# A change to a kernel

A Trainium2 kernel in raw Bass. Each change is traced through the code before it is run; then its result is given, and at the end why.

## The inputs

From the reference program:

~~~python
kernel_name = 'mk_metaformer_d2_conv_nhwc512_r4_a82363'
~~~

The reference program's inputs, by name, type and shape:

~~~text
x: float32 [16, 16, 16, 128]
L0_conv_Wq: float32 [128, 64]
L0_conv_bq: float32 [64]
L0_conv_Wk: float32 [128, 64]
L0_conv_bk: float32 [64]
L0_conv_Wv: float32 [128, 64]
L0_conv_bv: float32 [64]
L0_conv_Wr: float32 [64, 128]
L0_conv_br: float32 [128]
L0_ffn_Wg: float32 [128, 8]
L0_ffn_W1: float32 [8, 128, 512]
L0_ffn_b1: float32 [8, 512]
L0_ffn_W2: float32 [8, 512, 128]
L0_ffn_b2: float32 [8, 128]
L1_conv_kernel: float32 [3, 3, 16, 128]
L1_conv_bias: float32 [128]
L1_ffn_W1: float32 [512, 128]
L1_ffn_b1: float32 [512]
L1_ffn_W2: float32 [512, 512]
L1_ffn_b2: float32 [512]
L1_ffn_W3: float32 [128, 512]
L1_ffn_b3: float32 [128]
~~~

## The kernel

This version passes the check below. Parts that the changes do not touch are left out, as marked.

~~~python
from contextlib import ExitStack
import concourse.bass as bass
from concourse import mybir
F32 = mybir.dt.float32
F16 = mybir.dt.float16
BF16 = mybir.dt.bfloat16
ACT = mybir.ActivationFunctionType
ALU = mybir.AluOpType
AX = mybir.AxisListType
B, HW, C = 16, 16, 128
NPOS = HW * HW
TOK = B * NPOS
TILE = 512
IPT = TILE // NPOS
NT = TOK // TILE
PAIRS = NT // 2
QT = TILE // 128
DIM = 64
NE, HID = 8, 512
MC = HID // 128
TAPS = 9
PAD = HW + 2
STEPS = NPOS - 1
DT = 1.0 / STEPS
SUM = 4 * B
FULL = 6 * B
SCALE_V = 2.0 ** 8
SCALE_Y = 2.0 ** 18
SCALE_U = 2.0 ** 16
COEF = (DT / 2, DT, DT / 6)
COEF_OF = (0, 0, 1, 2)
LN_CONV, LN_TOK = 1e-6, 1e-5
GROUPS = NT * NE
SPG = 2
# ... lines 35 to 43 stand in the diff
S_STAT = S_TAIL + 1
S_CONV = S_STAT + 2 * NT
S_OUT = S_CONV + 2 * B
CONV_START = 4
CONV_PER_SLOT = (2, 2, 3, 3, 2, 2, 3, 2, 2, 2, 2, 2)
OGB = 4
OG = B // OGB
S_PLAIN = S_OUT + OG
# ... lines 52 to 54 left out
def build(nc, scores, x, wkq, wv, wr, bkq, bv, br, wg, w1, b1, w2, b2, ck, cb, r1, r2, r3, r3n, rb1, rb2, rb3, ident,
          iota, sel_e, out):
    ctx = ExitStack()
    with ctx:
        def sb(name, shape, dt=F32):
            return ctx.enter_context(nc.sbuf_tensor(name, shape, dt))
        def sem(name):
            return ctx.enter_context(nc.semaphore(name))
        X = sb("X", [128, TOK])
        N = sb("N", [128, TOK])
        ONES = sb("ONES", [128, 128])
        ID = sb("ID", [128, 128])
        D4 = sb("D4", [128, 4, TILE])
        SQ4 = sb("SQ4", [128, 4, TILE])
# ... lines 69 to 75 left out
        KQ = D
        V = sb("V", [DIM, 2, TILE])
# ... lines 78 to 96 left out
        W1HL, W2HL = sb("W1HL", [128, 2 * NE * HID], F16), sb("W2HL", [128, 2 * NE * HID], F16)
# ... lines 98 to 100 left out
        B1 = sb("B1", [128, NE * MC])
        B2 = sb("B2", [128, NE])
        B1E, B2E = sb("B1E", [128, MC]), sb("B2E", [128, 1])
# ... lines 104 to 108 left out
        G16 = G[:, 0:2048].bitcast(F16).rearrange("p (h m n) -> p h m n", h=2, m=MC)
# ... lines 110 to 115 left out
        NHL = sb("NHL", [128, TOK])
        W1F = NHL[:, :]
        NH = NHL[:, 0:TOK // 2].bitcast(F16)
        NL = NHL[:, TOK // 2:TOK].bitcast(F16)
# ... lines 120 to 122 left out
        NPF, NPH, NPL = (a.rearrange("p (y x) -> p y x", y=PAD) for a in
                         (G[:, 0:PADDED], G[:, PADDED:3 * PADDED // 2].bitcast(F16),
                          G[:, 3 * PADDED // 2:2 * PADDED].bitcast(F16)))
        CKH, CKL = sb("CKH", [128, TAPS * 128], F16), sb("CKL", [128, TAPS * 128], F16)
        PNH, PNL = sb("PNH", [128, PT], F16), sb("PNL", [128, PT], F16)
# ... lines 128 to 130 left out
        PGH = SQ[:, 0, :].bitcast(F16)[:, 0:2 * MC * PT].rearrange("p (a n) -> p a n", a=2)
        PGL = SQ[:, 1, :].bitcast(F16)[:, 0:2 * MC * PT].rearrange("p (a n) -> p a n", a=2)
        PACC = SD[:, 0, :].rearrange("p (e n) -> p e n", e=NE)
        PMO = sb("PMO", [128, PT])
        RH2, RL2 = sb("RH2", [128, MC, MC, 128], F16), sb("RL2", [128, MC, MC, 128], F16)
        RH3, RL3 = sb("RH3", [128, MC, 128], F16), sb("RL3", [128, MC, 128], F16)
        RHU = sb("RHU", [128, 3, MC, MC, 128], F16)
        RLU = sb("RLU", [128, 3, MC, MC, 128], F16)
        IDU, IDV = sb("IDU", [128, 128], BF16), sb("IDV", [128, 128], BF16)
        RB1, RB2 = sb("RB1", [128, MC]), sb("RB2", [128, MC])
        RB3, RB3D = sb("RB3", [128, 1]), sb("RB3D", [128, 1])
        G0 = sb("G0", [128, MC])
        CW = sb("CW", [128, MC, B])
        CI = sb("CI", [128, 4, MC, 2, B], F16)
# ... lines 145 to 150 stand in the diff
        Y = sb("Y", [128, B])
        YB = sb("YB", [128, B])
        UNSCALE = sb("UNSCALE", [128, B])
        HA, HB = sb("HA", [128, MC, 2, B], F16), sb("HB", [128, MC, 2, B], F16)
        HSS = sb("HSS", [128, MC, 2, B], F16)
        XIN = N[:, :].rearrange("p (t q c) -> p t q c", t=NT, q=QT)
        YS = N[:, :].rearrange("p (b s) -> p b s", b=B)
# ... lines 158 to 164 stand in the diff
        x_tr, x_c = sem("x_tr"), sem("x_c")
        ln_mean, ln_dev, ln_sq, ln_var, ln_log, ln_sd, ln_out = (
            sem("ln_" + k) for k in ("mean", "dev", "sq", "var", "log", "sd", "out"))
        at_pk, at_pv, at_kq, at_v, at_mk, at_mv, at_exp = (sem("at_" + k) for k in ("pk", "pv", "kq", "v", "mk", "mv", "exp"))
        at_tr, at_tk, at_prod, at_rp, at_gd, at_gds = (sem("at_" + k) for k in ("tr", "tk", "prod", "rp", "gd", "gds"))
        at_o, at_ot, at_y, at_x = (sem("at_" + k) for k in ("o", "ot", "y", "x"))
        g_l, g_v, g_e, g_ss, g_st, g_stc, g_sc = (sem("g_" + k) for k in ("l", "v", "e", "ss", "st", "stc", "sc"))
        pm_n, pm_s, pm_h, pm_g, pm_hi, pm_lo, pm_w, pm_e, pm_x, pm_ln, cv_p = (
            sem("pm_" + k) for k in ("n", "s", "h", "g", "hi", "lo", "w", "e", "x", "ln", "conv"))
        n_hi, n_lo, st_out, sc_in = (sem(k) for k in ("n_hi", "n_lo", "st_out", "sc_in"))
        mo_h, mo_hi, mo_f, mo_lo, mo_acc, mo_y, mo_x = (sem("mo_" + k) for k in ("h", "hi", "f", "lo", "acc", "y", "x"))
        b1e, b2e = sem("b1e"), sem("b2e")
        st_mean, st_dev, st_sq, st_var = (sem("st_" + k) for k in ("mean", "dev", "sq", "var"))
        cn_v, cn_s, cn_f, cn_h, cn_l, np_zero = (sem(k) for k in ("cn_v", "cn_s", "cn_f", "cn_h", "cn_l", "np_zero"))
        cv_p2, cv_y, cv_x = sem("cv_p2"), sem("cv_y"), sem("cv_x")
# ... lines 180 to 186 stand in the diff
            return bass.ts(2 * i + par, TILE)
        SMALL = [(WKQ[:, :], wkq), (WV[:, :], wv), (WR[:, :], wr), (BKQ[:, :], bkq),
                 (BV[:, :], bv), (BR[:, :], br), (WG[:, :], wg), (B1[:, :], b1), (B2[:, :], b2),
                 (CB[:, :], cb), (IOTA[:, :], iota), (SELE[:, :, :], sel_e)]
        ODE = [(RB1[:, :], rb1), (RB2[:, :], rb2), (RB3[:, :], rb3), (R1K[:, :], r1), (R2F, r2), (R3F, r3), (R3N, r3n)]
        flat_w, quarters = "p e m n -> p (e m n)", "p (q n) -> p q n"
        def quarter(q):
            parts = [(W1H.rearrange(flat_w), W1L.rearrange(flat_w), W1F, SCALE_M),
                     (W2H.rearrange(flat_w), W2L.rearrange(flat_w), W2F, SCALE_M),
                     (RH2[:].rearrange(flat_w), RL2[:].rearrange(flat_w), R2F, SCALE_V),
                     (RH3[:].rearrange("p m n -> p (m n)"), RL3[:].rearrange("p m n -> p (m n)"), R3F, DT / 6 * SCALE_Y),
                     (CKH[:, :], CKL[:, :], CK[:, :, :].rearrange("p t n -> p (t n)"), SCALE_C)]
            return [(*(a.rearrange(quarters, q=4)[:, bass.ds(q, 1)] for a in p[:3]), p[3]) for p in parts]
        def fused_quarter(q):
            return [(*(a[:, c, bass.ds(q, 1)].rearrange("p k m n -> p k (m n)") for a in (RHU, RLU)),
                     W13F[:, bass.ds(q, 1)], SCALE_U * COEF[c]) for c in range(3)]
# ... lines 203 to 209 left out
        def count(s, j, layer, h):
            return 16 * s + 4 * j + 2 * layer + h + 1
# ... lines 212 to 220 left out
        def moe_round(step, expert, i, late=True):
            def beside(slot):
                if late:
# ... lines 224 to 227 left out
        def moe_tail(step, expert):
            step(S_TAIL, False, lambda slot: expert(GROUPS - 1, slot + SLOTS))
        @block.sync
        def _(sp):
            sp.dma_start(ID[:, :], ident).then_inc(id_in, 16)
            for t in range(NT):
                sp.dma_start(XIN[:, t], x[t * TILE:(t + 1) * TILE, :].rearrange("(q p) c -> p q c", p=128)).then_inc(x_in[t], 16)
            for dst, src in SMALL:
                sp.dma_start(dst, src).then_inc(w_in, 16)
            for dst, src in ODE:
                sp.dma_start(dst, src).then_inc(rk_in, 16)
# ... lines 239 to 260 left out
        def _(gp):
            nc.gpsimd.memset(CK[:, :, :], 0.0).then_inc(ck_zero, 1)
            g = nc.gpsimd
            gp.wait_ge(rk_in, 16 * len(ODE))
            gp.wait_ge(mw_in, 32)
            gp.wait_ge(ck_in, 16 * 8)
            for q in range(4):
                for hi, _lo, src, scale in quarter(q):
                    t = g.tensor_scalar(hi, src, scale, None, ALU.mult)
# ... lines 270 to 281 stand in the diff
            def gelu_low(i, m):
                gp.wait_ge(mo_f, MC * i + m + 1)
                g.tensor_tensor(GL[:, m], GF[:, m % 2], GH[:, m], ALU.subtract).then_inc(mo_lo, 1)
            def add(i):
                gp.wait_ge(mo_y, PIECES * (i + 1))
                tok = bass.ts(i // NE if isinstance(i, int) else gp.snap(i // NE), TILE)
                g.tensor_tensor(X[:, tok], X[:, tok], TMP, ALU.add).then_inc(mo_x, 1)
# ... lines 289 to 314 stand in the diff
                g.tensor_tensor(X[:, tok], X[:, tok], TMPC, ALU.add).then_inc(cv_x, 1)
            gp.wait_ge(cv_x, B)
# ... lines 317 to 325 stand in the diff
        @block.tensor
        def _(pe):
            mm = nc.tensor.matmul
            def layer_norm(p, beside):
                def mean(t):
                    mm(PS[t][:, :], ONES[:, :], X[:, bass.ts(t, TILE)], start=True, stop=True).then_inc(ln_mean, 1)
                for t in range(NT // 2):
                    mean(t)
                for t in range(NT):
                    pe.wait_ge(ln_sq, NT * p + t + 1)
                    mm(PS[t][:, :], ONES[:, :], SQ4[:, t % 4], start=True, stop=True).then_inc(ln_var, 1)
# ... lines 337 to 341 left out
            for t in range(NT):
# ... lines 343 to 345 left out
                for q in range(QT):
                    tr = nc.tensor.transpose(PA[t % 2][:, bass.ts(q, 128)], XIN[:, t, q], ID[:, :])
# ... lines 348 to 350 left out
            def fuse(half):
                if half == 0:
                    pe.wait_ge(rk_in, 16 * len(ODE))
                    pe.wait_ge(ln_log, NT // 2)
                    for k in range(MC):
                        t = mm(PS[k][:, :], R3N[:, bass.ts(k, 128)], R1K[:, :], start=True, stop=True)
# ... lines 357 to 359 left out
            def project(i):
                for par in range(2):
                    mm(PS[4 + par][:, :], WKQ[:, :], N[:, tile(i, par)], start=True, stop=True).then_inc(at_pk, 1)
                for par in range(2):
                    mm(PS[6 + par][0:DIM, :], WV[:, :], N[:, tile(i, par)], start=True, stop=True).then_inc(at_pv, 1)
            def attention_round(i, nxt=True):
                for par in range(2):
                    pe.wait_ge(at_exp, 2 * i + par + 1)
                    for q in range(QT):
                        t = nc.tensor.transpose(PA[par][:, bass.ts(q, 128)], KQ[:, par, bass.ts(q, 128)], ID[:, :])
# ... lines 370 to 372 left out
                for par in range(2):
                    pe.wait_ge(at_tk, 2 * i + par + 1)
                    for b in range(IPT):
                        for h in range(2):
                            t = mm(PB[par][0:DIM, bass.ts(b, DIM)], TK[:, par, 2 * b + h, 0:DIM],
                                   TK[:, par, 2 * b + h, DIM:128], start=(h == 0), stop=(h == 1))
                    t.then_inc(at_gd, 1)
                for par in range(2):
                    pe.wait_ge(at_gds, 2 * i + par + 1)
                    for b in range(IPT):
                        t = mm(PA[par][:, bass.ts(b, NPOS)], GD[:, par, b], V[:, par, bass.ts(b, NPOS)],
                               start=True, stop=True)
                    t.then_inc(at_o, 1)
                for par in range(2):
                    pe.wait_ge(at_ot, 2 * i + par + 1)
                    mm(PB[par][:, :], WR[:, :], OT[:, par], start=True, stop=True).then_inc(at_y, 1)
# ... lines 389 to 395 left out
            def logits(half):
                if half == 0:
                    pe.wait_ge(w_lo, 4)
                    pe.wait_ge(ln_log, NT + NT // 2)
                    for m in range(MC):
                        t = mm(PS[1][:, m:m + 1], R1K[:, bass.ts(m, 128)], RB3[:, :], start=(m == 0), stop=(m == MC - 1))
                    t.then_inc(rk_g0, 1)
                for t in range(NT // 2 * half, NT // 2 * (half + 1)):
                    pe.wait_ge(ln_out, NT + t + 1)
                    for n in range(QT * t, QT * (t + 1)):
                        r = mm(PS[0][:, bass.ts(n, NE)], N[:, bass.ts(n, 128)], WG[:, :], start=True, stop=True)
# ... lines 407 to 409 left out
            def turn(half):
                for b in range(B):
                    t = nc.tensor.transpose(PS[4 + b // 4][0:NE, bass.ts(b % 4, 128)], GP[:, 2 * b + half], ID[:, :])
                    if b % 4 == 3:
                        t.then_inc(g_st, 1)
            pe.wait_ge(g_ss, 1)
            turn(0)
            pe.wait_ge(g_stc, 4)
            for e in range(NE):
                t = mm(PS[3][:, bass.ts(e, PT)], SELE[:, e], STC[:, :], start=True, stop=True)
# ... lines 420 to 422 left out
            def down(e):
                pe.wait_ge(pm_lo, e + 1)
                acc = PS[2][:, bass.ts(e, PT)]
                for m in range(MC):
                    c = bass.ts(m, PT)
                    mm(acc, W2H[:, e, m], PGH[:, e % 2, c], start=(m == 0), stop=False)
                    mm(acc, W2L[:, e, m], PGH[:, e % 2, c], start=False, stop=False)
                    t = mm(acc, W2H[:, e, m], PGL[:, e % 2, c], start=False, stop=(m == MC - 1))
                t.then_inc(pm_w, 1)
            for e in range(NE):
                if e >= 2:
                    pe.wait_ge(pm_g, e - 1)
                for m in range(MC):
                    h = PS[e % 2][:, bass.ts(m, PT)]
                    mm(h, W1H[:, e, m], PNH[:, :], start=True, stop=False)
                    mm(h, W1L[:, e, m], PNH[:, :], start=False, stop=False)
                    t = mm(h, W1H[:, e, m], PNL[:, :], start=False, stop=True)
# ... lines 440 to 446 left out
            mm(PA[0][:, 0:PT], ONES[:, :], XP[:, :], start=True, stop=True).then_inc(ln_mean, 1)
            pe.wait_ge(ln_sq, 2 * NT + 1)
            mm(PB[0][:, 0:PT], ONES[:, :], SQ[:, 0, 0:PT], start=True, stop=True).then_inc(ln_var, 1)
            pe.wait_ge(ck_in, 16 * 8)
            pe.wait_ge(pm_ln, 1)
            for n in range(SUB):
                y, x_ = n // 2, n % 2
                t = mm(PA[1][:, 0:B], CK[:, 3 * (y + 1) + x_ + 1], corners(PMO[:, :])[:, :, y, x_],
# ... lines 455 to 457 left out
            mm(PA[0][:, 0:B], ONES[:, :], X1[:, :], start=True, stop=True).then_inc(ln_mean, 1)
            pe.wait_ge(ln_sq, 2 * NT + 2)
            mm(PB[0][:, 0:B], ONES[:, :], SQ[:, 0, 0:B], start=True, stop=True).then_inc(ln_var, 1)
            pe.wait_ge(rk_y, 1)
            for m in range(MC):
                t = mm(PS[3][:, bass.ts(m, B)], R1K[:, bass.ts(m, 128)], Y[:, :], start=(m == 0), stop=(m == MC - 1))
            t.then_inc(rk_u0, 1)
            PP, PK = (PS[0:2], PS[2:4]), PS[4]
            W = 2 * 2 * B
# ... lines 467 to 473 stand in the diff
                        for k in ks:
                            mm(out[m // 2][:, 2 * B * (m % 2):2 * B * (m % 2) + B], lo[:, k, m], src[:, k, 0],
                               start=False, stop=False)
                def high(ks, ms, stop):
                    for m in ms:
                        for k in ks:
                            t = mm(out[m // 2][:, bass.ts(m % 2, 2 * B)], hi[:, k, m], src[:, k], start=False,
                                   stop=(stop and m % 2 == 1 and k == 3))
                    return t
                pe.wait_ge(rk_hi, count(s, j, lay, 0))
                low((0, 1), range(MC))
# ... lines 485 to 491 stand in the diff
                pe.wait_ge(rk_lo, count(s, j, lay, 1))
                high((2, 3), (0, 1), True).then_inc(rk_p, 1)
                high((1,), (3,), False)
# ... lines 495 to 506 stand in the diff
                    pe.wait_ge(mo_y, PIECES * g)
                for lay, m, k in PE_ORDER[slot] if slot < SLOTS else ():
                    if lay == 0:
                        if k == 0 and m >= 2:
                            pe.wait_ge(mo_f, MC * g + m - 1)
                        w = (W1L if k == 1 else W1H)
                        v = (NL if k == 2 else NH)[:, bass.ts(g // NE, TILE)]
# ... lines 514 to 523 left out
                    t = mm(out[:, :], w, v, start=start, stop=stop)
                    if k == 2 and lay == 0:
                        t.then_inc(mo_h, 1)
                    elif stop:
                        t.then_inc(mo_acc, 1)
            def keep_clock():
                mm(PS[7][:, :], CKH[:, 0:128], CKL[:, 0:TILE], start=True, stop=True)
            def statistics(t, slot):
                if 4 <= slot < 11 or slot == SLOTS - 1:
                    keep_clock()
                if slot < 4:
                    r = mm(PS[5][:, bass.ts(slot, 128)], ONES[:, :], X[:, bass.ds(t * TILE + 128 * slot, 128)],
# ... lines 536 to 539 left out
                if 0 <= q < 4:
                    if q == 0:
                        pe.wait_ge(st_sq, t + 1)
                    r = mm(PS[6][:, bass.ts(q, 128)], ONES[:, :], SQ[:, 0, bass.ts(q, 128)], start=True, stop=True)
                    if q == 3:
                        r.then_inc(st_var, 1)
            def conv(t, slot):
# ... lines 547 to 550 left out
                for n in range(begin, begin + CONV_PER_SLOT[c]) if c >= 0 else ():
# ... lines 552 to 557 left out
                    r = mm(PS[5][:, 0:NPOS], (CKL if k == 1 else CKH)[:, bass.ts(tap, 128)],
                           (NPL if k == 2 else NPH)[:, dy:dy + HW, dx:dx + HW], start=(n == 0), stop=(n == 3 * TAPS - 1))
                    if n == 3 * TAPS - 1:
                        r.then_inc(cv_p2, 1)
            def step(s, first, beside=lambda slot: None, r=0):
                for j in range(4):
# ... lines 564 to 588 stand in the diff
            pe.wait_ge(n_lo, 1)
            pe.wait_ge(g_sc, 8)
            step(0, True)
            moe_round(step, expert, -1, late=False)
            with pe.Fori(0, GROUPS - 1) as i:
                moe_round(step, expert, i)
# ... lines 595 to 600 left out
            with pe.Fori(0, B) as t:
                for r in range(2):
                    step(S_CONV + 2 * t + r, False, lambda slot, t=t: conv(t, slot), r)
            def give(i, slot):
                keep_clock()
                q = slot - 2
                if 0 <= q < OGB:
                    if q == 0:
                        pe.wait_ge(o_s, i + 1)
                    r = nc.tensor.transpose(PS[5][:, bass.ts(q, 128)], FIRST_SUM[:, q], ID[:, :])
                    if q == OGB - 1:
                        r.then_inc(o_tr, 1)
                if slot == 7:
                    pe.wait_ge(o_c, i + 1)
            with pe.Fori(0, OG) as i:
                step(S_OUT + i, False, lambda slot, i=i: give(i, slot))
# ... lines 617 to 624 stand in the diff
                    t = nc.tensor.transpose(PS[i][:, bass.ts(q, 128)], second_sum(i)[:, q], ID[:, :])
                t.then_inc(o_tr, 1)
        @block.scalar
        def _(act):
            A = nc.scalar.activation
# ... lines 630 to 701 left out
            for e in range(NE):
# ... lines 703 to 705 left out
                for m in range(MC):
                    c = bass.ts(m, PT)
                    t = A(PGF[:, e % 2, c], PS[e % 2][:, c], ACT.Gelu, bias=B1[:, MC * e + m:MC * e + m + 1], scale=1.0 / SCALE_M)
# ... lines 709 to 721 left out
            def expert(g, slot):
                first = isinstance(g, int) and g == 0
                if slot in ACT_ORDER:
                    m, full = ACT_ORDER[slot]
# ... lines 726 to 728 left out
                    else:
                        act.wait_ge(mo_h, MC * g + m + 1)
                        if m == 0:
                            act.wait_ge(b1e, g + 1)
                            if not first:
                                act.wait_ge(mo_acc, g)
                    A(GF[:, m % 2] if full else GH[:, m], PS[5 + m % 2][:, :], ACT.Gelu,
                      bias=B1E[:, m:m + 1], scale=1.0 / SCALE_M).then_inc(mo_f if full else mo_hi, 1)
            def statistics(t, slot):
                if slot == 10:
                    act.wait_ge(st_dev, t + 1)
                    A(SQ[:, 0], DD[:, bass.ts(t, TILE)], ACT.Square).then_inc(st_sq, 1)
                if slot == 14:
                    act.wait_ge(st_var, t + 1)
                    nc.scalar.copy(LV[:, bass.ts(t, TILE)], PS[6][:, :]).then_inc(cn_v, 1)
# ... lines 744 to 752 left out
            def step(s, first, beside=lambda slot: None, r=0):
                for j in range(4):
                    for lay, hi, scale in ((0, HA, SCALE_U), (1, HB, SCALE_V)):
                        for h in range(2):
                            act.wait_ge(rk_r, count(s, j, lay, h))
                            src, full = (PSUM[:, 2 * lay + h, c:c + 2 * B].rearrange("p (m b) -> p m b", m=2) for c in (SUM, FULL))
                            A(hi[:, 2 * h:2 * h + 2, 0], src, ACT.Tanh, scale=1.0 / scale).then_inc(rk_hi, 1)
                            A(full, src, ACT.Tanh, scale=1.0 / scale).then_inc(rk_f, 1)
                        beside(8 * r + 2 * j + lay)
            act.wait_ge(w_lo, 4)
            step(0, True)
            moe_round(step, expert, -1, late=False)
# ... lines 765 to 775 left out
            with act.Fori(0, B) as t:
                for r in range(2):
                    step(S_CONV + 2 * t + r, False, lambda slot, t=t: conv(t, slot), r)
# ... lines 779 to 782 left out
            with act.Fori(0, OG) as i:
                step(S_OUT + i, False, lambda slot, i=i: give(i, slot))
            with act.Fori(S_PLAIN, STEPS) as s:
# ... lines 786 to 790 left out
        def _(dve):
            v = nc.vector
            TT, TS, STT = v.tensor_tensor, v.tensor_scalar, v.scalar_tensor_tensor
            def layer_norm(p):
                for i in range(NT // 4):
                    for k in range(4):
                        dve.wait_ge(ln_mean, NT * p + 4 * i + k + 1)
                        TT(D4[:, k], X[:, bass.ts(4 * i + k, TILE)], PS[4 * i + k][:, :], ALU.subtract).then_inc(ln_dev, 1)
                    for k in range(4):
                        dve.wait_ge(ln_sd, NT * p + 4 * i + k + 1)
                        TT(N[:, bass.ts(4 * i + k, TILE)], D4[:, k], SQ4[:, k], ALU.mult).then_inc(ln_out, 1)
# ... lines 802 to 808 left out
            def maxima(i, which):
                src, done, at_m = ((KQ, at_kq, at_mk), (V, at_v, at_mv))[which]
                for par in range(2):
                    dve.wait_ge(done, 2 * i + par + 1)
                    v.tensor_reduce(NM[:, par, bass.ts(which, IPT)], src[0:DIM, par].rearrange("p (b n) -> p b n", b=IPT),
                                    AX.X, ALU.max, negate=True).then_inc(at_m, 1)
            def attention_round(i, nxt=True):
                if nxt:
                    maxima(i + 1, 0)
                for par in range(2):
                    dve.wait_ge(at_rp, 2 * i + par + 1)
                    dve.wait_ge(at_gd, 2 * i + par + 1)
                    for b in range(IPT):
                        t = TS(GD[:, par, b, 0:DIM], PB[par][0:DIM, bass.ts(b, DIM)], RP[:, par, b:b + 1], None, ALU.mult)
                    t.then_inc(at_gds, 1)
                for hi, lo, src, scale in fused_quarter(i):
                    t = TS(hi, src, scale, None, ALU.mult)
# ... lines 826 to 834 left out
            def residual(i):
                for par in range(2):
                    dve.wait_ge(at_y, 2 * i + par + 1)
                    STT(X[:, tile(i, par)], PB[par][:, :], BR[:, :], X[:, tile(i, par)], ALU.add, ALU.add).then_inc(at_x, 1)
            def low_halves(i):
                dve.wait_ge(w_hi, i + 1)
                for hi, lo, src, scale in quarter(i):
                    STT(lo, src, scale, hi, ALU.mult, ALU.subtract)
                dve.wait_ge(u_hi, i + 1)
                for hi, lo, src, scale in fused_quarter(i):
                    t = STT(lo, src, scale, hi, ALU.mult, ALU.subtract)
                t.then_inc(w_lo, 1)
            def reciprocals(i):
                for par in range(2):
                    dve.wait_ge(at_exp, 2 * i + par + 1)
                    TT(RP[:, par], SE[:, par, 0:IPT], SE[:, par, IPT:2 * IPT], ALU.mult).then_inc(at_prod, 1)
# ... lines 851 to 854 left out
            maxima(0, 1)
            reciprocals(0)
            dve.wait_ge(w13_out, MC)
            with dve.Fori(0, PAIRS - 1) as i:
                attention_round(i)
# ... lines 860 to 884 stand in the diff
                ins.then_inc(g_v, 1)
                dve.wait_ge(g_v, links[0])
            ALL = [128, NT * QT, NE]
            def wide(k):
                return GR[:, k].unsqueeze(2).to_broadcast(ALL)
# ... lines 890 to 893 left out
            link(TT(GA[:, :, :], LOGITS, wide(0), ALU.subtract))
            dve.wait_ge(g_e, 1)
            link(v.tensor_reduce(GR[:, 1], GP[:, :, :], AX.X, ALU.add))
            link(v.reciprocal(GR[:, 1], GR[:, 1]))
            link(TT(GP[:, :, :], GP[:, :, :], wide(1), ALU.mult))
            link(v.tensor_reduce(GR[:, 2], GP[:, :, :], AX.X, ALU.max))
            link(TT(GA[:, :, :], GP[:, :, :], wide(2), ALU.is_lt))
            link(STT(GA[:, :, :], GA[:, :, :], float(NE), IO, ALU.mult, ALU.add))
            link(v.tensor_reduce(GR[:, 3], GA[:, :, :], AX.X, ALU.min))
            link(TT(GO[:, :, :], IO, wide(3), ALU.is_equal))
            link(STT(GQ[:, :, :], GO[:, :, :], -2.0, GP[:, :, :], ALU.mult, ALU.add))
            link(v.tensor_reduce(GR[:, 4], GQ[:, :, :], AX.X, ALU.max))
            link(TT(GA[:, :, :], GQ[:, :, :], wide(4), ALU.is_lt))
            link(STT(GA[:, :, :], GA[:, :, :], float(NE), IO, ALU.mult, ALU.add))
            link(v.tensor_reduce(GR[:, 5], GA[:, :, :], AX.X, ALU.min))
            link(TT(GQ[:, :, :], IO, wide(5), ALU.is_equal))
            link(TT(GO[:, :, :], GO[:, :, :], GQ[:, :, :], ALU.add))
            link(STT(GR[:, 6], GR[:, 2], 1e-6, GR[:, 4], ALU.add, ALU.add))
            link(v.reciprocal(GR[:, 6], GR[:, 6]))
            link(TS(GR[:, 6], GR[:, 6], 1.0 / SCALE_M, None, ALU.mult))
            link(TT(GP[:, :, :], GP[:, :, :], GO[:, :, :], ALU.mult))
            TT(GP[:, :, :], GP[:, :, :], wide(6), ALU.mult).then_inc(g_ss, 1)
# ... lines 916 to 921 stand in the diff
                    dve.wait_ge(pm_w, e - 1)
# ... lines 923 to 928 stand in the diff
            dve.wait_ge(pm_e, 1)
            dve.wait_ge(pm_s, 1)
            TT(PACC, PACC, PS[3][:, :].rearrange("p (e n) -> p e n", e=NE), ALU.mult).then_inc(pm_e, 1)
            dve.wait_ge(pm_e, 2)
            v.tensor_reduce(PMO[:, :], PACC.rearrange("p e n -> p n e"), AX.X, ALU.add).then_inc(pm_e, 1)
            dve.wait_ge(pm_e, 3)
            TT(corners(XP[:, :]), corner(X[:, :]), corners(PMO[:, :]), ALU.add).then_inc(pm_x, 1)
            for n, (width, src, out) in enumerate(((PT, XP, PMO), (B, X1, Y))):
                dve.wait_ge(ln_mean, 2 * NT + n + 1)
                dve.wait_ge(pm_x, n + 1)
                TT(D[:, 0, 0:width], src[:, :], PA[0][:, 0:width], ALU.subtract).then_inc(ln_dev, 1)
                dve.wait_ge(ln_sd, 2 * NT + n + 1)
                TT(out[:, :], D[:, 0, 0:width], SD[:, 0, 0:width], ALU.mult).then_inc(pm_ln if n == 0 else rk_y, 1)
                if n == 0:
                    dve.wait_ge(cv_p, 1)
                    STT(X1[:, :], PA[1][:, 0:B], CB[:, :], corners(XP[:, :])[:, :, 0, 0], ALU.add, ALU.add).then_inc(pm_x, 1)
            dve.wait_ge(rk_y, 1)
            TS(YB[:, :], Y[:, :], SCALE_Y, None, ALU.mult)
            dve.wait_ge(rk_u0, 1)
            TT(US[:, :].rearrange("p (m b) -> p m b", m=MC), PS[3][:, 0:MC * B].rearrange("p (m b) -> p m b", m=MC),
               RB1[:, :].unsqueeze(2).to_broadcast([128, MC, B]), ALU.add).then_inc(rk_us, 1)
            dve.wait_ge(rk_us, 14)
            US3 = US[:, :].rearrange("p (m b) -> p m b", m=MC)
            v.tensor_copy(AI[:, :, 0], US3).then_inc(rk_us, 1)
            dve.wait_ge(rk_us, 15)
            TT(AI[:, :, 1], US3, AI[:, :, 0], ALU.subtract).then_inc(rk_ai, 1)
            BOTH = PSUM[:, 0:2, SUM:SUM + 2 * B]
            FULLB = PSUM[:, 2:4, FULL:FULL + 2 * B]
            def quad(a):
                if len(a.shape) == 2:
                    return a.rearrange("p (h m b) -> p h m b", h=2, m=2)
                if a.shape[1] == 2:
# ... lines 961 to 967 stand in the diff
                    dve.wait_ge(mo_f, MC * g + MC)
                    v.tensor_copy(B1E[:, :], B1[:, bass.ts((g + 1) % NE, MC)]).then_inc(b1e, 1)
                h = slot - ACC_SLOT
                if 0 <= h < PIECES:
                    if h == 0:
                        dve.wait_ge(b2e, g + 1)
                        dve.wait_ge(mo_acc, g + 1)
                        dve.wait_ge(sc_in, 16 * g + 16)
                    c = bass.ts(h, TILE // PIECES)
                    STT(TMP[:, c], PS[7][:, c], B2E[:, :], SC[:, c], ALU.add, ALU.mult).then_inc(mo_y, 1)
                if slot == SCALE_SLOT and not last:
                    dve.wait_ge(mo_y, PIECES * (g + 1))
                    dve.wait_ge(mo_x, g + 1)
                    v.tensor_copy(B2E[:, :], B2[:, bass.ds((g + 1) % NE, 1)]).then_inc(b2e, 1)
            def statistics(t, slot):
                if slot in (3, 4, 7, 9):
# ... lines 984 to 986 left out
                    tok = bass.ds(t * TILE + 128 * q, 128)
                    r = TT(DD[:, tok], X[:, tok], PS[5][:, bass.ts(q, 128)], ALU.subtract)
                    if q == 3:
                        r.then_inc(st_dev, 1)
            def conv(t, slot):
                if slot in (1, 2):
# ... lines 993 to 996 left out
                    src = [a.rearrange("p (y x) -> p y x", y=8) for a in
                           (DD[:, bass.ds(t * NPOS + 128 * q, 128)], SD[:, 0, bass.ts(q, 128)])]
                    r = TT(NPF[:, 1 + y:9 + y, 1:HW + 1], src[0], src[1], ALU.mult)
                    if q == 1:
                        r.then_inc(cn_f, 1)
            def summed_low():
                TT(quad(HSS[:, :, 1]), quad(SF), quad(HSS[:, :, 0]), ALU.subtract).then_inc(rk_hs, 1)
# ... lines 1004 to 1010 stand in the diff
                        for h in range(2):
                            bank = PSUM[:, 2 * lay + h]
                            dve.wait_ge(rk_p, count(s, j, lay, h))
# ... lines 1014 to 1022 stand in the diff
                        for h in range(2):
                            dve.wait_ge(rk_f, count(s, j, lay, h))
                            full = PSUM[:, 2 * lay + h, FULL:FULL + 2 * B].rearrange("p (m b) -> p m b", m=2)
                            sl = slice(2 * h, 2 * h + 2)
                            TT(hi[:, sl, 1], full, hi[:, sl, 0], ALU.subtract).then_inc(rk_lo, 1)
# ... lines 1028 to 1056 stand in the diff
            with dve.Fori(0, GROUPS - 1) as i:
                moe_round(step, expert, i)
            moe_tail(step, expert)
            with dve.Fori(0, NT) as t:
                for r in range(2):
                    step(S_STAT + 2 * t + r, False, lambda slot, t=t: statistics(t, slot), r)
            with dve.Fori(0, B) as t:
                for r in range(2):
                    step(S_CONV + 2 * t + r, False, lambda slot, t=t: conv(t, slot), r)
            with dve.Fori(S_OUT, STEPS) as s:
                step(s, False)
# ... lines 1068 to 1073 stand in the diff
                TT(second_sum(i), half_images(X, i, 1), half_images(N, i, 1), ALU.add).then_inc(o_s, 1)
def kernel(**inputs):
    import numpy as np
    import concourse.bacc as bacc
    from concourse.bass_utils import run_bass_kernel_spmd
    f = {k: np.asarray(a) for k, a in inputs.items()}
# ... lines 1080 to 1110 left out
    scores = nc.dram_tensor("scores", (GROUPS, TILE), F32).ap()
# ... lines 1112 to 1114 left out
~~~

## The check

Each version is built for the chip and then run in the instruction-level simulator with its race detector on. The run must end, and the outputs must be finite and agree with the reference within bounds. A version can fail by a data race, a semaphore race, a deadlock, NaN or inf, wrong values, a read of memory that it has not written, or a refusal by the build. The simulator fills memory that was never written with NaN and refuses most reads of bytes that still belong to an earlier tile.

## Change 1, to the kernel above

~~~diff
--- before.py
+++ after.py
@@ -35,9 +35,9 @@
 SLOTS = 8 * SPG
 SCALE_M = 2.0 ** 8
 PRODUCTS = [(layer, m, k) for layer in range(2) for m in range(MC) for k in range(3)]
-PER_SLOT = (1, 2, 2, 1, 1, 1, 2, 2, 2, 1, 2, 1, 1, 1, 2, 2)
+PER_SLOT = (0, 2, 2, 1, 2, 1, 2, 1, 2, 2, 2, 1, 2, 1, 2, 1)
 PE_ORDER = [PRODUCTS[sum(PER_SLOT[:n]):sum(PER_SLOT[:n + 1])] for n in range(SLOTS)]
-ACT_ORDER = {1: (0, False), 2: (0, True), 3: (1, False), 4: (1, True), 6: (2, False), 7: (2, True), 8: (3, False),
+ACT_ORDER = {2: (0, False), 3: (0, True), 4: (1, False), 5: (1, True), 6: (2, False), 7: (2, True), 8: (3, False),
              9: (3, True)}
 BIAS_SLOT, ACC_SLOT, PIECES, SCALE_SLOT = 12, SLOTS + 1, 4, SLOTS + 7
 S_TAIL = 1 + SPG * GROUPS
@@ -145,6 +145,7 @@
         R1K = sb("R1K", [128, HID])
         UI = sb("UI", [128, MC, 2, B], F16)
         AI = sb("AI", [128, MC, 2, B], F16)
+        UT = sb("UT", [128, MC, 2, B], F16)
         US = sb("US", [128, MC * B])
         VS = sb("VS", [128, MC * B])
         FS = sb("FS", [128, MC * B])
@@ -158,7 +159,7 @@
         PSUM = ctx.enter_context(nc.psum_tensor("PSUM", [128, 8, 512], F32))
         PS = [PSUM[:, i] for i in range(8)]
         PA, PB = PS[0:2], PS[2:4]
-        AF, SF = PS[4][:, MC * B:2 * MC * B], PS[4][:, 2 * MC * B:3 * MC * B]
+        SF = PS[4][:, 2 * MC * B:3 * MC * B]
         id_in, w_in, rk_in, mw_in, ck_in = (sem(k) for k in ("id_in", "w_in", "rk_in", "mw_in", "ck_in"))
         x_in = [sem(f"x_in{t}") for t in range(NT)]
         ck_zero, consts, w_hi, u_hi, w_lo = (sem(k) for k in ("ck_zero", "consts", "w_hi", "u_hi", "w_lo"))
@@ -180,7 +181,7 @@
         rk_13, w13_out, rk_g0, rk_us = sem("rk_13"), sem("w13_out"), sem("rk_g0"), sem("rk_us")
         rk_p, rk_r, rk_hi, rk_f, rk_lo = (sem("rk_" + k) for k in ("p", "r", "hi", "f", "lo"))
         rk_u0, rk_ai, rk_uh, rk_u = (sem("rk_" + k) for k in ("u0", "ai", "uh", "u"))
-        rk_s, rk_hs, rk_k, rk_y, rk_ys = (sem("rk_" + k) for k in ("s", "hs", "k", "y", "ys"))
+        rk_s, rk_hs, rk_k, rk_yd, rk_y, rk_ys = (sem("rk_" + k) for k in ("s", "hs", "k", "yd", "y", "ys"))
         o_s, o_tr, o_c, o_out = (sem("o_" + k) for k in ("s", "tr", "c", "out"))
         block = ctx.enter_context(nc.Block())
         def tile(i, par):
@@ -270,12 +271,18 @@
                 t.then_inc(w_hi, 1)
             gp.wait_ge(ln_out, 2 * NT)
             gp.wait_ge(w_lo, 4)
+            gp.wait_ge(g_ss, 1)
             g.tensor_copy(NH, N[:, :]).then_inc(n_hi, 1)
             gp.wait_ge(n_hi, 1)
-            g.tensor_tensor(NL, N[:, :], NH, ALU.subtract).then_inc(n_lo, 1)
+            for t in range(NT):
+                r = g.tensor_tensor(NL[:, bass.ts(t, TILE)], N[:, bass.ts(t, TILE)], NH[:, bass.ts(t, TILE)], ALU.subtract)
+            r.then_inc(n_lo, 1)
             gp.wait_ge(rk_y, 1)
             gp.wait_ge(n_lo, 1)
             nc.gpsimd.tensor_copy(YS[:, :, 0], Y[:, :]).then_inc(rk_ys, 1)
+            def base_low(s):
+                gp.wait_ge(rk_u, 4 * s + 3)
+                g.tensor_tensor(AI[:, :, 1], VS[:, :].rearrange("p (m b) -> p m b", m=MC), AI[:, :, 0], ALU.subtract).then_inc(rk_ai, 1)
             def store(s):
                 gp.wait_ge(rk_y, s + 1)
                 g.tensor_tensor(YS[:, :, bass.ds(s, 1)], YB[:, :].unsqueeze(2), UNSCALE[:, :].unsqueeze(2), ALU.mult).then_inc(rk_ys, 1)
@@ -289,26 +296,32 @@
             def moe_round(i, late=True):
                 s = SPG * (i + 1) + 1
                 gelu_low(i + 1, 0)
+                base_low(s)
                 if late:
                     add(i)
                 gelu_low(i + 1, 1)
                 store(s)
                 gelu_low(i + 1, 2)
                 gelu_low(i + 1, 3)
+                base_low(s + 1)
                 store(s + 1)
+            base_low(0)
             moe_round(-1, False)
             with gp.Fori(0, GROUPS - 1) as i:
                 moe_round(i)
+            base_low(S_TAIL)
             add(GROUPS - 1)
             store(S_TAIL)
             g.memset(NPH, 0.0).then_inc(np_zero, 1)
             g.memset(NPL, 0.0).then_inc(np_zero, 1)
             with gp.Fori(S_STAT, S_CONV) as s:
+                base_low(s)
                 store(s)
             with gp.Fori(0, B) as t:
                 gp.wait_ge(cn_h, t + 1)
                 g.tensor_tensor(inside(NPL), inside(NPF), inside(NPH), ALU.subtract).then_inc(cn_l, 1)
                 for r in range(2):
+                    base_low(S_CONV + 2 * t + r)
                     store(S_CONV + 2 * t + r)
                 gp.wait_ge(cv_y, t + 1)
                 tok = bass.ts(t, NPOS)
@@ -317,9 +330,11 @@
             gp.wait_ge(rk_ys, S_CONV)
             with gp.Fori(0, OG) as i:
                 g.tensor_tensor(FIRST_SUM, half_images(X, i, 0), half_images(N, i, 0), ALU.add).then_inc(o_s, 1)
+                base_low(S_OUT + i)
                 store(S_OUT + i)
                 gp.wait_ge(o_tr, i + 1)
             with gp.Fori(S_PLAIN, STEPS) as s:
+                base_low(s)
                 store(s)
             gp.wait_ge(rk_y, STEPS + 1)
             g.tensor_tensor(YS[:, :, STEPS], YB[:, :], UNSCALE[:, :], ALU.mult).then_inc(rk_ys, 1)
@@ -467,7 +482,7 @@
             def inject(lay, ident, what, start):
                 for h in range(2):
                     mm(PP[lay][h][:, 0:W], ident[:, :], what[:, 2 * h:2 * h + 2], start=start, stop=False)
-            def layer(s, j, lay, hi, lo, src, late):
+            def layer(s, j, lay, hi, lo, src):
                 out = PP[1 - lay]
                 def low(ks, ms):
                     for m in ms:
@@ -485,7 +500,6 @@
                 pe.wait_ge(rk_hi, count(s, j, lay, 1))
                 low((2, 3), (0, 1))
                 low((2,), (2,))
-                late()
                 pe.wait_ge(rk_lo, count(s, j, lay, 0))
                 high((0, 1), (0, 1, 2), False)
                 high((0,), (3,), False)
@@ -495,12 +509,13 @@
                 low((3,), (2,))
                 low((2, 3), (3,))
                 high((2, 3), (2, 3), True).then_inc(rk_p, 1)
-            def state_product(part):
+            def state_high():
                 for k in range(MC):
-                    t = mm(PK[:, 0:B], (RL3 if part == 1 else RH3)[:, k], HSS[:, k, part // 2],
-                           start=(part == 0 and k == 0), stop=(part == 2 and k == MC - 1))
-                if part == 2:
-                    t.then_inc(rk_k, 1)
+                    mm(PK[:, 0:2 * B], RH3[:, k], HSS[:, k], start=(k == 0), stop=False)
+            def state_low():
+                for k in range(MC):
+                    t = mm(PK[:, 0:B], RL3[:, k], HSS[:, k, 0], start=False, stop=(k == MC - 1))
+                t.then_inc(rk_k, 1)
             def expert(g, slot):
                 first = isinstance(g, int) and g == 0
                 if slot == SLOTS // 2 and not first:
@@ -564,25 +579,24 @@
                     if j or not first:
                         pe.wait_ge(rk_s, 4 * s + j)
                     inject(1, IDV, CI[:, 3], True)
-                    if j == 2 and not first:
-                        state_product(1)
                     beside(8 * r + 2 * j)
-                    layer(s, j, 0, RH2, RL2, HA, lambda: None)
+                    layer(s, j, 0, RH2, RL2, HA)
                     if j == 1 and not first:
                         pe.wait_ge(rk_hs, s)
-                        state_product(0)
+                        state_high()
                     if j == 2 and not first:
-                        state_product(2)
+                        state_low()
                     beside(8 * r + 2 * j + 1)
-                    pe.wait_ge(rk_u, 4 * s + j + 1)
-                    inject(0, IDU, CI[:, COEF_OF[j]], True)
                     if j < 3:
+                        pe.wait_ge(rk_u, 4 * s + j + 1)
+                        inject(0, IDU, CI[:, COEF_OF[j]], True)
                         inject(0, IDU, UI, False)
-                    def late(j=j):
-                        if j == 3:
-                            pe.wait_ge(rk_ai, s + 2)
-                            inject(0, IDU, AI, False)
-                    layer(s, j, 1, RHU[:, COEF_OF[j]], RLU[:, COEF_OF[j]], HB, late)
+                    else:
+                        pe.wait_ge(rk_ai, s + 2)
+                        inject(0, IDU, AI, True)
+                        pe.wait_ge(rk_u, 4 * s + 4)
+                        inject(0, IDU, UT, False)
+                    layer(s, j, 1, RHU[:, COEF_OF[j]], RLU[:, COEF_OF[j]], HB)
             pe.wait_ge(rk_ai, 1)
             for h in range(2):
                 mm(PP[0][h][:, 0:W], IDU[:, :], AI[:, 2 * h:2 * h + 2], start=True, stop=True).then_inc(rk_p, 1)
@@ -617,8 +631,8 @@
             with pe.Fori(S_PLAIN, STEPS) as s:
                 step(s, False, lambda slot: keep_clock())
             pe.wait_ge(rk_hs, STEPS)
-            for part in range(3):
-                state_product(part)
+            state_high()
+            state_low()
             for i in range(OG):
                 pe.wait_ge(o_s, OG + i + 1)
                 for q in range(OGB):
@@ -860,25 +874,27 @@
             attention_round(PAIRS - 1, False)
             dve.wait_ge(at_x, NT)
             layer_norm(1)
-            dve.wait_ge(rk_g0, 1)
-            dve.wait_ge(rk_in, 16 * len(ODE))
-            TS(IDU[:, :], ID[:, :], SCALE_U, None, ALU.mult)
-            TS(IDV[:, :], ID[:, :], SCALE_V, None, ALU.mult)
-            v.tensor_copy(B1E[:, :], B1[:, 0:MC]).then_inc(b1e, 1)
-            TS(B2[:, :], B2[:, :], SCALE_M, None, ALU.mult)
-            v.memset(UNSCALE[:, :], 1.0 / SCALE_Y)
-            TS(RB3D[:, :], RB3[:, :], DT * SCALE_Y, None, ALU.mult)
-            v.tensor_copy(G0[:, :], PS[1][:, 0:MC]).then_inc(rk_us, 1)
-            dve.wait_ge(rk_us, 1)
-            v.tensor_copy(B2E[:, :], B2[:, 0:1]).then_inc(b2e, 1)
-            for n in range(4):
+            def identities():
+                dve.wait_ge(rk_g0, 1)
+                dve.wait_ge(rk_in, 16 * len(ODE))
+                TS(IDU[:, :], ID[:, :], SCALE_U, None, ALU.mult)
+                TS(IDV[:, :], ID[:, :], SCALE_V, None, ALU.mult)
+                v.tensor_copy(B1E[:, :], B1[:, 0:MC]).then_inc(b1e, 1)
+                TS(B2[:, :], B2[:, :], SCALE_M, None, ALU.mult)
+                v.memset(UNSCALE[:, :], 1.0 / SCALE_Y)
+                TS(RB3D[:, :], RB3[:, :], DT * SCALE_Y, None, ALU.mult)
+                v.tensor_copy(G0[:, :], PS[1][:, 0:MC]).then_inc(rk_us, 1)
+                dve.wait_ge(rk_us, 1)
+                v.tensor_copy(B2E[:, :], B2[:, 0:1]).then_inc(b2e, 1)
+            def constant(i):
+                n = (0, 1, 3, 2)[i]
                 src = (G0 if n < 3 else RB2)[:, :].unsqueeze(2).to_broadcast([128, MC, B])
                 TS(CW[:, :, :], src, COEF[n] if n < 3 else 1.0, None, ALU.mult).then_inc(rk_us, 1)
-                dve.wait_ge(rk_us, 2 + 3 * n)
+                dve.wait_ge(rk_us, 2 + 3 * i)
                 v.tensor_copy(CI[:, n, :, 0], CW[:, :, :]).then_inc(rk_us, 1)
-                dve.wait_ge(rk_us, 3 + 3 * n)
+                dve.wait_ge(rk_us, 3 + 3 * i)
                 TT(CI[:, n, :, 1], CW[:, :, :], CI[:, n, :, 0], ALU.subtract).then_inc(rk_us, 1)
-                dve.wait_ge(rk_us, 4 + 3 * n)
+                dve.wait_ge(rk_us, 4 + 3 * i)
             links = [0]
             def link(ins):
                 links[0] += 1
@@ -916,6 +932,7 @@
             v.tensor_copy(corners(PNH[:, :]), corner(N[:, :])).then_inc(pm_n, 1)
             dve.wait_ge(pm_n, 1)
             TT(corners(PNL[:, :]), corner(N[:, :]), corners(PNH[:, :]), ALU.subtract).then_inc(pm_n, 1)
+            identities()
             for e in range(NE):
                 dve.wait_ge(pm_g, e + 1)
                 if e >= 2:
@@ -923,6 +940,8 @@
                 v.tensor_copy(PGH[:, e % 2], PGF[:, e % 2]).then_inc(pm_hi, 1)
                 dve.wait_ge(pm_hi, e + 1)
                 TT(PGL[:, e % 2], PGF[:, e % 2], PGH[:, e % 2], ALU.subtract).then_inc(pm_lo, 1)
+                if 3 <= e < 7:
+                    constant(e - 3)
             dve.wait_ge(pm_w, NE)
             TT(PACC, PS[2][:, :].rearrange("p (e n) -> p e n", e=NE), B2[:, :].unsqueeze(2).to_broadcast([128, NE, PT]),
                ALU.add).then_inc(pm_e, 1)
@@ -961,7 +980,7 @@
                     return a.rearrange("p h (m b) -> p h m b", m=2)
                 return a.rearrange("p (h m) b -> p h m b", h=2)
             def two(a):
-                return a[:, :].rearrange("p (h n) -> p h n", h=2)
+                return a.rearrange("p (h n) -> p h n", h=2)
             def expert(g, slot):
                 last = isinstance(g, int) and g == GROUPS - 1
                 if slot == BIAS_SLOT and not last:
@@ -1004,7 +1023,10 @@
             def state(s):
                 dve.wait_ge(rk_k, s)
                 dve.wait_ge(rk_ys, s)
-                STT(YB[:, :], PS[4][:, 0:B], RB3D[:, :], YB[:, :], ALU.add, ALU.add).then_inc(rk_y, 1)
+                STT(YB[:, :], PS[4][:, 0:B], RB3D[:, :], YB[:, :], ALU.add, ALU.add).then_inc(rk_yd, 1)
+            def state_end(s):
+                dve.wait_ge(rk_yd, s)
+                TT(YB[:, :], PS[4][:, B:2 * B], YB[:, :], ALU.add).then_inc(rk_y, 1)
             def step(s, first, beside=lambda slot: None, r=0):
                 for j in range(4):
                     for lay, hi in ((0, HA), (1, HB)):
@@ -1014,9 +1036,6 @@
                             v.tensor_reduce(bank[:, SUM:SUM + 2 * B].rearrange("p (m b) -> p m b", m=2),
                                             bank[:, 0:4 * B].rearrange("p (m c b) -> p m b c", m=2, c=2),
                                             AX.X, ALU.add).then_inc(rk_r, 1)
-                        if lay == 1 and j == 3:
-                            dve.wait_ge(rk_u, 4 * s + 4)
-                            TT(quad(AI[:, :, 1]), quad(AF), quad(AI[:, :, 0]), ALU.subtract).then_inc(rk_ai, 1)
                         if lay == 0 and j == 0 and not first:
                             dve.wait_ge(rk_s, 4 * s)
                             summed_low()
@@ -1028,29 +1047,36 @@
                         if lay == 0:
                             if j == 0:
                                 TS(quad(UI[:, :, 0]), quad(BOTH), 1.0 / SCALE_U, None, ALU.mult).then_inc(rk_uh, 1)
-                                TS(two(VS), BOTH, -1.0 / 3.0 / SCALE_U, None, ALU.mult)
-                                dve.wait_ge(rk_uh, s + 1)
+                                STT(two(VS[:, :]), BOTH, -1.0 / 3.0 / SCALE_U, two(CW[:, :, :].rearrange("p m b -> p (m b)")), ALU.mult, ALU.add)
+                                dve.wait_ge(rk_uh, 2 * s + 1)
                                 STT(quad(UI[:, :, 1]), quad(BOTH), 1.0 / SCALE_U, quad(UI[:, :, 0]), ALU.mult,
                                     ALU.subtract).then_inc(rk_u, 1)
-                            elif j < 3:
-                                dve.wait_ge(rk_u, 4 * s + j)
-                                STT(two(VS), BOTH, j / 3.0 / SCALE_U, two(VS), ALU.mult, ALU.add).then_inc(rk_u, 1)
+                            elif j == 1:
+                                dve.wait_ge(rk_u, 4 * s + 1)
+                                STT(two(VS[:, :]), BOTH, 1.0 / 3.0 / SCALE_U, two(VS[:, :]), ALU.mult, ALU.add).then_inc(rk_u, 1)
+                            elif j == 2:
+                                dve.wait_ge(rk_u, 4 * s + 2)
+                                STT(quad(AI[:, :, 0]), quad(BOTH), 2.0 / 3.0 / SCALE_U, quad(VS[:, :]), ALU.mult, ALU.add)
+                                STT(two(VS[:, :]), BOTH, 2.0 / 3.0 / SCALE_U, two(VS[:, :]), ALU.mult, ALU.add).then_inc(rk_u, 1)
                             else:
-                                dve.wait_ge(rk_u, 4 * s + 3)
-                                STT(quad(AI[:, :, 0]), quad(BOTH), 1.0 / 3.0 / SCALE_U, quad(VS[:, :]), ALU.mult, ALU.add)
-                                STT(two(AF), BOTH, 1.0 / 3.0 / SCALE_U, two(VS), ALU.mult, ALU.add).then_inc(rk_u, 1)
+                                TS(quad(UT[:, :, 0]), quad(BOTH), 1.0 / 3.0 / SCALE_U, None, ALU.mult).then_inc(rk_uh, 1)
+                                dve.wait_ge(rk_uh, 2 * s + 2)
+                                STT(quad(UT[:, :, 1]), quad(BOTH), 1.0 / 3.0 / SCALE_U, quad(UT[:, :, 0]), ALU.mult,
+                                    ALU.subtract).then_inc(rk_u, 1)
                         else:
+                            if j == 2 and not first:
+                                state(s)
                             if j == 0:
-                                v.tensor_copy(two(FS), FULLB).then_inc(rk_s, 1)
+                                v.tensor_copy(two(FS[:, :]), FULLB).then_inc(rk_s, 1)
                             elif j < 3:
                                 dve.wait_ge(rk_s, 4 * s + j)
-                                STT(two(FS), FULLB, 2.0, two(FS), ALU.mult, ALU.add).then_inc(rk_s, 1)
+                                STT(two(FS[:, :]), FULLB, 2.0, two(FS[:, :]), ALU.mult, ALU.add).then_inc(rk_s, 1)
                             else:
                                 dve.wait_ge(rk_s, 4 * s + 3)
                                 TT(quad(HSS[:, :, 0]), quad(FULLB), quad(FS[:, :]), ALU.add)
-                                TT(two(SF), FULLB, two(FS), ALU.add).then_inc(rk_s, 1)
+                                TT(two(SF), FULLB, two(FS[:, :]), ALU.add).then_inc(rk_s, 1)
                             if j == 2 and not first:
-                                state(s)
+                                state_end(s)
                         beside(8 * r + 2 * j + lay)
             step(0, True)
             moe_round(step, expert, -1, late=False)
@@ -1068,6 +1094,7 @@
             dve.wait_ge(rk_s, 4 * STEPS)
             summed_low()
             state(STEPS)
+            state_end(STEPS)
             dve.wait_ge(cv_x, B)
             dve.wait_ge(rk_ys, STEPS + 1)
             for i in range(OG):
~~~

### Trace

1. Hunks in order:
- `PER_SLOT` and `ACT_ORDER` are respaced (PS[5], PS[6], PS[7], `mo_*`).
- `UT` is added, `[128, MC, 2, B]` F16.
- `AF` in PS[4] is dropped; `rk_yd` is added.
- GpSimd waits `g_ss` before NH, and NL is split by tile.
- `base_low(s)` is added (VS, AI, `rk_u`, `rk_ai`) with a call beside every step.
- On the PE, `late` goes; `state_product` becomes `state_high`/`state_low` on PS[4]. At j=3, AI is injected first with start=True, then UT.
- On DVE, the setup becomes `identities()` and `constant(i)`, called inside the expert precompute (PS[1], G0, CW, CI, IDU, IDV, B2).
- `two` takes an AP; `state` is split into `state` and `state_end`; VS absorbs CW; AI[0] is formed at j=2, UT at j=3.

2. Slots. The new `PER_SLOT` sums to 11 in slots 0 to 7 and 13 in slots 8 to 15, which is 24. Products 0 to 2 end in slot 2, where ACT now takes m=0. Product 6 falls in slot 4 and waits `mo_f` MC*g+1, given in ACT slot 3. Product 9 falls in slot 6 and waits for the value given in ACT slot 5. Product 12, the first into PS[7], falls in slot 8, after `pe.wait_ge(mo_y, PIECES * g)`. No cycle appears.

3. `base_low` counts. The initial AI gives `rk_ai` 1 and `base_low(0)` gives 2, which PE step 0 wants at j=3 (s+2). Round -1 calls s=1 and 2. The 63 looped rounds reach s=128, and `base_low(S_TAIL)` is 129. Every later loop calls it once per step. In a middle round GpSimd reaches `base_low(s)` after `mo_f` of slot 3, which does not depend on j=3. `add(i)` needs DVE slots 1 to 4. No deadlock is found.

4. Does DVE overwrite VS while GpSimd reads it? The next VS write, step s+1 j=0, follows `rk_p` of that step. PE gives that only after `pe.wait_ge(rk_ai, s + 2)`, so the read is ordered. AI[0] at s+1 j=2 is ordered by the same chain. AI[1] is written by GpSimd after `rk_u` 4(s+1)+3, later than the PE's read.

5. Arithmetic. `constant` visits n = 0, 1, 3, 2, so CW ends as COEF[2]*G0, the term formerly injected as CI[:, 2]. VS is -1/3 p0 + CW, then +1/3 p1 and +2/3 p2; UT adds 1/3 p3. The sum equals the old one. `rk_uh` now rises twice a step, matching 2s+1 and 2s+2. `rk_us` still ends at 13 before US, so the wait for 14 holds.

6. State. `state_high` writes PS[4][:, 0:32] from HSS high and low; `state_low` adds into 0:16. SF lies at columns 128:192. `state(s)` waits `rk_k` s and brings `rk_yd` to s; `state_end(s)` waits for it, then adds columns 16:32. HSS is rewritten at j=3, after `rk_k`. `rk_y` still rises once a step. This closes.

7. PE at j=3. The old order was `pe.wait_ge(rk_u, 4 * s + j + 1)` and then the start=True inject into PP[0], banks 0 and 1. The new order is `pe.wait_ge(rk_ai, s + 2)`, `inject(0, IDU, AI, True)`, and only then `pe.wait_ge(rk_u, 4 * s + 4)`. Who still reads banks 0 and 1? DVE does, after its last `rk_lo` at lay 0: `TS(quad(UT[:, :, 0]), quad(BOTH), ...)` and the following STT, with `BOTH = PSUM[:, 0:2, SUM:SUM + 2 * B]`.

8. Does another wait order them? `rk_ai` s+2 follows from `rk_u` 4s+3, given at j=2, before these reads. The PE's last wait in `layer(s, 3, 0, ...)` is `rk_lo` count(s,3,0,1). DVE gives that before the UT pair. After it the PE issues matmuls into banks 2 and 3, and then the inject. Step 0 has values `rk_ai` 2 and `rk_u` 3, and both inject waits are met while UT may still be pending. The columns differ (0:64 written, 64:96 read), but bank and quadrants are the same. The Trainium skill's PSUM page says a TensorE write and a VectorE read of one bank and quadrant must be ordered even at disjoint addresses. Nothing printed orders this pair, so it is an unordered bank conflict, recurring every step.

9. `identities()` moved. It holds `v.tensor_copy(G0[:, :], PS[1][:, 0:MC])`, a read of the `rk_g0` product. It used to run before `g_ss`; now it follows the second `pm_n` increment. Who writes PS[1] next? In the PE expert loop, `h = PS[e % 2][:, bass.ts(m, PT)]` with e=1, m=0 writes PS[1] from column 0 with start=True.

10. What does PE e=1 wait for? The `pm_g` wait applies only from e=2. Its input PNH/PNL is ready at `pm_n` 2, which DVE gives before `identities()`. DVE then runs two identity scalings, a B1E copy, the B2 scaling, a memset and an RB3D scaling before the G0 copy. Meanwhile PE runs the e=0 matmuls and then e=1. Formerly the G0 copy came ahead of `g_ss` and `pm_n` on the same DVE queue, so a PE wait on those covered it. Lines 420-422 and 440-446 are left out and could hold an `rk_us` wait. In the printed lines nothing orders the overwrite behind the read, and here the bytes overlap: G0 could receive expert activations.

11. Other users of the moved setup. B2 is scaled by `identities()` before the PACC add on the same engine. `constant(0..3)` runs at e=3..6, before US and AI, and CI is first injected after `rk_ai` 1. IDU and IDV are likewise ready. UT is written in full, both halves, before its inject. The NL split still increments once, on the last of in-order GpSimd work where each core handles its own partitions.

12. Weighing. The G0 read against the e=1 matmuls is met first in the run, if no unseen wait covers it. The AI inject against the BOTH reads is fully visible and recurs in every step. Both are accesses with no ordering. Counts and arithmetic elsewhere close, so the forecast is a data race, possibly reported as a PSUM bank conflict.

Verdict before the run: it fails with a data race (chance of passing: 12 in 100).

### Result

The version failed with a data race.

~~~text
PsumBankConflict: PSUM bank conflict (core 0): PE WRITE(PSUM) and the earlier DVE READ(PSUM) both use PSUM bank 1, partitions 0-31, and nothing orders them: the earlier instruction is DVE instruction #167 and engine PE is only synchronized with DVE instructions through #160.
Prior Instruction I-7231 : DVE TensorCopy out=[dt.float32@G0_set:[[4, 128], [1, 4]]] in=[dt.float32@PSUM_set+512:[[4096, 128], [1, 4]]]  update:S[rk_us]++1
Current Instruction I-693 :  PE Matmult out=[dt.float32@PSUM_set+512:[[4096, 128], [1, 64]]] in=[dt.float16@PNH_set:[[64, 128], [1, 64]], dt.float16@W1HL_set+512:[[8192, 128], [1, 128]]] start_tensor_calc=True stop_tensor_calc=False tile_size=(128, 128) tile_position=(0, 0) 
~~~

## Trying a fix

Step 10 found it: DVE #167 is the G0 copy of PS[1], six instructions past #160, the second pm_n increment; I-693 is e=1's first matmul. PE must wait for rk_us 1. Step 8's AI inject likewise needs its rk_u wait first.

~~~diff
--- before.py
+++ after.py
@@ -448,4 +448,6 @@
                 if e >= 2:
                     pe.wait_ge(pm_g, e - 1)
+                elif e == 1:
+                    pe.wait_ge(rk_us, 1)
                 for m in range(MC):
                     h = PS[e % 2][:, bass.ts(m, PT)]
@@ -594,6 +596,6 @@
                     else:
                         pe.wait_ge(rk_ai, s + 2)
+                        pe.wait_ge(rk_u, 4 * s + 4)
                         inject(0, IDU, AI, True)
-                        pe.wait_ge(rk_u, 4 * s + 4)
                         inject(0, IDU, UT, False)
                     layer(s, j, 1, RHU[:, COEF_OF[j]], RLU[:, COEF_OF[j]], HB)
~~~

The first rk_us increment belongs to the G0 copy, which needs only earlier PE work, so the wait at e=1 orders the banks without a cycle. rk_u 4s+4 follows both UT reads and needs nothing from the delayed injects. No count or space changes. The remaining risk is a later fault in left-out lines or in the respaced expert slots that the early stop hid. Chance of passing: 83 in 100.

The patched version passed the check.

The pass confirms that the patch, which adds one wait and moves another, clears the reported conflict; it was not run on a chip. The patch cures the fault. It gives up the e=1 matmuls' overlap with the DVE setup up to the G0 copy and an AI inject ahead of the UT reads. No run tested the moved `rk_u` wait alone. "six instructions past #160" is false: #167 is seven past. "needs only earlier PE work" omits the copy's `rk_in` wait.

## Why change 1 failed

The rule is that two engines' accesses to one PSUM bank and quadrant must be ordered; it is in the message and on the Trainium skill's PSUM page. Before the change the G0 copy stood on the DVE queue ahead of `g_ss` and `pm_n`, so a PE wait on an increment behind it covered the read.

On a chip, overlap raises `PSUM_COLLISION`; a late read would also take expert data for G0. Harm is possible there; not run.

The trace in hindsight. The forecast was right. Step 10 decided it: DVE gives `pm_n` 2 "before `identities()`", and the `pm_g` wait starts only at e=2. Step 10 allowed that left-out PE lines might hold an `rk_us` wait; the result settles that none covers this read. Step 7's second fault, AI injected with start=True before `rk_u` 4s+4 while DVE may read BOTH, was not reached by the first run; the patched version moves that wait ahead of the AI inject, so it lacks the fault. One sentence of step 8 is false: at step 0, with `rk_u` at 3, only the `rk_ai` wait ahead of the AI inject is met. The wait ahead of the UT inject wants `rk_u` 4, which the second UT write itself gives. The fault that step 8 describes needs only the first of these.

To carry over. When an access to a PSUM bank is moved later on its engine, find each other engine's next access to the same quadrants of that bank and check that the waits at or before it cover the moved access's new place, not merely the increment that used to follow it.
